# Rescheduling a five-engine pipelined kernel: separate PSUM hand-off for the bias-part transpose, constant loads moved to another queue, weight-magnitude sums split between two engines

A Trainium2 kernel in raw Bass, reviewed for correctness before it was run.

## The reference

~~~python
import numpy as np
import jax
import jax.numpy as jnp
def _softmax(x, axis=-1):
    return jax.nn.softmax(x, axis=axis)
def _gelu(x):
    return jax.nn.gelu(x, approximate=True)
def _silu(x):
    return jax.nn.silu(x)
def _sigmoid(x):
    return jax.nn.sigmoid(x)
def _layernorm(x, axis=-1, eps=1e-05):
    m = jnp.mean(x, axis=axis, keepdims=True)
    v = jnp.var(x, axis=axis, keepdims=True)
    return (x - m) / jnp.sqrt(v + eps)
def _scatter_add(tgt, idx, src, axis=0):
    return tgt.at[idx].add(src)
def _segment_sum(src, seg, n):
    return jax.ops.segment_sum(src, seg, n)
kernel_name = 'mk_xattn_ffn_d1_seqx_r8_071066'
def setup_inputs(seed: int=0):
    np.random.seed(seed)
    _w = jnp.asarray
    def _rec_inputs():
        import jax
        import jax.numpy as jnp
        _rk = jax.random.key(seed)
        x = -0.0002928 + 1 * jax.random.normal(jax.random.fold_in(_rk, 1), (16, 128, 256), jnp.float32)
        _lenS = 128 - jax.random.randint(jax.random.fold_in(_rk, 7), (16,), 0, max(1, 128 // 4) + 1, jnp.int32)
        _lenS2 = 128 - jax.random.randint(jax.random.fold_in(_rk, 8), (16,), 0, max(1, 128 // 4) + 1, jnp.int32)
        fside_S2_0 = -0.00337071 + 1.01897 * jax.random.normal(jax.random.fold_in(_rk, 11), (128,), jnp.float32)
        _ctx_2048P = jax.random.normal(jax.random.fold_in(_rk, 12), (16, 16, 256), jnp.float32)
        _ctx_2048c = jax.random.dirichlet(jax.random.fold_in(_rk, 512), 0.3 * jnp.ones((16,), jnp.float32), (16, 128))
        _ctx_2048t = jnp.einsum('bsk,bkd->bsd', _ctx_2048c, _ctx_2048P)
        _ctx_2048t = _ctx_2048t * jax.lax.rsqrt(jnp.mean(jnp.square(_ctx_2048t)) + 1e-12) * 0.953939
        ctx_2048 = 0.000675642 + 1.00031 * (_ctx_2048t + 0.3 * jax.random.normal(jax.random.fold_in(_rk, 612), (16, 128, 256), jnp.float32))
        return (x, fside_S2_0, ctx_2048)
    x, fside_S2_0, ctx_2048 = _rec_inputs()
    def _L0_xattn_setup():
        import jax, jax.numpy as jnp
        import numpy as np
        key = jax.random.key(seed)
        ks = jax.random.split(key, 5)
        B, D, L, NH = (2, 128, 256, 8)
        H = D // NH
        return {'v': jax.random.normal(ks[0], (B, D, L), jnp.float32), 'k': jax.random.normal(ks[1], (H, L), jnp.float32) * 0.1, 'bias': jax.random.normal(ks[2], (D,), jnp.float32), 'x1': jax.random.normal(ks[3], (B, D, L), jnp.float32), 'x2': jax.random.normal(ks[4], (B, D, L), jnp.float32), 'num_heads': NH}
    _L0_xattn_all = _L0_xattn_setup()
    _L0_xattn_in = {k: v for k, v in _L0_xattn_all.items() if k in ('k',)}
    del _L0_xattn_all
    def _L0_ffn_setup():
        import jax, jax.numpy as jnp
        import numpy as np
        D_MODEL = 256
        HIDDEN = 4 * D_MODEL
        B, S = (2, 512)
        def bit_linear(x, w, b):
            gamma_x = jnp.clip(jnp.max(jnp.abs(x), axis=-1, keepdims=True), 1e-05, None)
            scale_x = 127.0 / gamma_x
            x_dq = jnp.clip(jnp.round(x * scale_x), -128.0, 127.0) / scale_x
            x_ste = x + jax.lax.stop_gradient(x_dq - x)
            gamma_w = jnp.clip(jnp.mean(jnp.abs(w)), 1e-05, None)
            w_dq = jnp.clip(jnp.round(w / gamma_w), -1.0, 1.0) * gamma_w
            w_ste = w + jax.lax.stop_gradient(w_dq - w)
            return jnp.einsum('bsd,hd->bsh', x_ste, w_ste) + b
        key = jax.random.key(seed)
        ks = jax.random.split(key, 7)
        std = 0.02
        return {'x': jax.random.normal(ks[0], (B, S, D_MODEL), dtype=jnp.float32), 'gate_w': jax.random.normal(ks[1], (HIDDEN, D_MODEL), dtype=jnp.float32) * std, 'gate_b': jnp.zeros((HIDDEN,), dtype=jnp.float32), 'val_w': jax.random.normal(ks[2], (HIDDEN, D_MODEL), dtype=jnp.float32) * std, 'val_b': jnp.zeros((HIDDEN,), dtype=jnp.float32), 'out_w': jax.random.normal(ks[3], (D_MODEL, HIDDEN), dtype=jnp.float32) * std, 'out_b': jnp.zeros((D_MODEL,), dtype=jnp.float32)}
    _L0_ffn_all = _L0_ffn_setup()
    _L0_ffn_in = {k: v for k, v in _L0_ffn_all.items() if k in ('gate_w', 'gate_b', 'val_w', 'val_b', 'out_w', 'out_b')}
    del _L0_ffn_all
    return {'x': x, 'fside_S2_0': fside_S2_0, 'ctx_2048': ctx_2048, 'L0_xattn_k': _L0_xattn_in['k'], 'L0_ffn_gate_w': _L0_ffn_in['gate_w'], 'L0_ffn_gate_b': _L0_ffn_in['gate_b'], 'L0_ffn_val_w': _L0_ffn_in['val_w'], 'L0_ffn_val_b': _L0_ffn_in['val_b'], 'L0_ffn_out_w': _L0_ffn_in['out_w'], 'L0_ffn_out_b': _L0_ffn_in['out_b']}
def reference(x, fside_S2_0, ctx_2048, L0_xattn_k, L0_ffn_gate_w, L0_ffn_gate_b, L0_ffn_val_w, L0_ffn_val_b, L0_ffn_out_w, L0_ffn_out_b):
    import jax
    import jax.numpy as jnp
    def _L0_xattn_ref(v, k, bias, x1, x2, num_heads):
        import jax, jax.numpy as jnp
        import numpy as np
        B, D, L = v.shape
        H = D // num_heads
        fft_size = 2 * L
        vr = v.reshape(B, H, num_heads, L)
        x1r = x1.reshape(B, H, num_heads, L)
        x2r = x2.reshape(B, H, num_heads, L)
        kv = vr[:, :, :, None, :] * x2r[:, :, None, :, :]
        k_f = jnp.fft.rfft(k.astype(jnp.float32), n=fft_size)
        y = jnp.fft.irfft(jnp.fft.rfft(kv, n=fft_size) * k_f[None, :, None, None, :], n=fft_size)[..., :L]
        skip = bias.astype(jnp.float32).reshape(H, num_heads)[None, :, :, None, None]
        y = y + kv * skip
        out = jnp.einsum('bhijl,bhil->bhjl', y, x1r)
        return out.reshape(B, D, L)
    def _L0_ffn_ref(x, gate_w, gate_b, val_w, val_b, out_w, out_b):
        import jax, jax.numpy as jnp
        import numpy as np
        D_MODEL = 256
        HIDDEN = 4 * D_MODEL
        B, S = (2, 512)
        def bit_linear(x, w, b):
            gamma_x = jnp.clip(jnp.max(jnp.abs(x), axis=-1, keepdims=True), 1e-05, None)
            scale_x = 127.0 / gamma_x
            x_dq = jnp.clip(jnp.round(x * scale_x), -128.0, 127.0) / scale_x
            x_ste = x + jax.lax.stop_gradient(x_dq - x)
            gamma_w = jnp.clip(jnp.mean(jnp.abs(w)), 1e-05, None)
            w_dq = jnp.clip(jnp.round(w / gamma_w), -1.0, 1.0) * gamma_w
            w_ste = w + jax.lax.stop_gradient(w_dq - w)
            return jnp.einsum('bsd,hd->bsh', x_ste, w_ste) + b
        gate = jax.nn.silu(bit_linear(x, gate_w, gate_b))
        val = bit_linear(x, val_w, val_b)
        return bit_linear(gate * val, out_w, out_b)
    x = x + _L0_xattn_ref(_layernorm(x, axis=-1), L0_xattn_k, fside_S2_0, ctx_2048, ctx_2048, 8)
    x = x + _L0_ffn_ref(_layernorm(x, axis=-1), L0_ffn_gate_w, L0_ffn_gate_b, L0_ffn_val_w, L0_ffn_val_b, L0_ffn_out_w, L0_ffn_out_b)
    return x
_drawn_inputs = setup_inputs
def setup_inputs(seed=0):
    import zlib
    import numpy as np
    out = dict(_drawn_inputs(seed))
    spreads = {'L0_ffn_gate_b': (0.0, 0.8), 'L0_ffn_val_b': (0.0, 0.8), 'L0_ffn_out_b': (0.0, 0.422)}
    factors = {'L0_ffn_gate_w': 8.0, 'L0_ffn_val_w': 8.0, 'L0_ffn_out_w': 8.0}
    for name, (base, spread) in spreads.items():
        noise = np.random.default_rng([zlib.crc32(name.encode()), seed]).standard_normal(out[name].shape)
        drawn = base * np.exp(spread * noise) if base else spread * noise
        out[name] = jnp.asarray(drawn.astype(out[name].dtype))
    for name, factor in factors.items():
        out[name] = (out[name] * factor).astype(out[name].dtype)
    return out
~~~

## The kernel before

This version passed the check below.

~~~python
from contextlib import ExitStack
import concourse.bass as bass
from concourse import mybir
B, D, L = 16, 128, 256
NH = 8
TILES = D // NH
P = 128
HALVES = L // P
PAIRS = B * NH * NH
UNIT = 512
HIDDEN = 4 * L
HCH = HIDDEN // P
LN_EPS = 1e-5
CLIP = 1e-5
QMAX = 127.0
ROUND = float(3 << 22)
OFFSET = 0x3F80
ROUND_BITS = ROUND + OFFSET
FIRST = -3
LAST = TILES + 4
LOOP = (4, TILES - 4)
def build(nc, x_d, c_d, ct_d, toep_d, skip_d, gw_d, vw_d, ow_d, bias_d, ob_d,
          ident_d, blocks_d, out_d):
    f32, bf16, i16 = mybir.dt.float32, mybir.dt.bfloat16, mybir.dt.int16
    ALU, ACT, AX = mybir.AluOpType, mybir.ActivationFunctionType, mybir.AxisListType
    ctx = ExitStack()
    with ctx:
        def sb(name, shape, dt=f32):
            return ctx.enter_context(nc.sbuf_tensor(name, shape, dt))
        def sem(name):
            return ctx.enter_context(nc.semaphore(name))
        x_all = sb("x_all", [P, TILES * L])
        c_all = sb("c_all", [P, TILES * L])
        ct_all = sb("ct_all", [P, TILES * L])
        skip_all = sb("skip_all", [P, TILES])
        toep = sb("toep", [P, 2, L])
        v = sb("v", [P, 2, L])
        xs = sb("xs", [P, L])
        xc = sb("xc", [P, L])
        squares1 = sb("squares1", [P, L])
        squares2 = sb("squares2", [P, L])
        scaled2 = sb("scaled2", [P, L])
        vT = sb("vT", [P, 2, L])
        kv = sb("kv", [P, 2, HALVES * PAIRS])
        vc = sb("vc", [P, 2, L])
        skipsum = sb("skipsum", [P, 2, P])
        x2 = sb("x2", [P, 2, L])
        x2c = sb("x2c", [P, 2, L])
        xq = sb("xq", [P, 2, L])
        xqT = sb("xqT", [P, 2, L], bf16)
        aT = sb("aT", [P, 2, P], bf16)
        scales = sb("scales", [P, 2, 2])
        out_scale = sb("out_scale", [P, 2, 1])
        res = sb("res", [P, 2, L])
        prod = sb("prod", [P, HALVES * PAIRS])
        sum4 = sb("sum4", [P, HALVES * PAIRS // 2])
        sum2 = sb("sum2", [P, HALVES * PAIRS // 4])
        sum1 = sb("sum1", [P, L])
        term = sb("term", [P, 2, L])
        silu_g = sb("silu_g", [P, HIDDEN])
        hid = sb("hid", [P, 2, HIDDEN])
        hq = sb("hq", [P, HIDDEN])
        hqT = sb("hqT", [P, HIDDEN], bf16)
        a_parts = sb("a_parts", [P, P], bf16)
        mean1 = sb("mean1", [P, 1])
        var1 = sb("var1", [P, 1])
        ve1 = sb("ve1", [P, 1])
        rstd1 = sb("rstd1", [P, 1])
        mean2 = sb("mean2", [P, 1])
        var2 = sb("var2", [P, 1])
        ve2 = sb("ve2", [P, 1])
        rstd2 = sb("rstd2", [P, 1])
        xmax = sb("xmax", [P, 1])
        range_x = sb("range_x", [P, 1])
        inv_x = sb("inv_x", [P, 1])
        quant_x = sb("quant_x", [P, 2, 1])
        rest = sb("rest", [P, 2])
        hmax = sb("hmax", [P, 1])
        range_h = sb("range_h", [P, 1])
        inv_h = sb("inv_h", [P, 1])
        quant_h = sb("quant_h", [P, 1])
        ident = sb("ident", [P, P])
        ident16 = sb("ident16", [P, P], bf16)
        ones = sb("ones", [P, P])
        blocks = sb("blocks", [P, P])
        minus_half = sb("minus_half", [P, 1])
        w_raw = sb("w_raw", [P, 3, 2 * HIDDEN])
        w_clip = sb("w_clip", [P, 2 * HIDDEN])
        w_round = sb("w_round", [P, 2 * HIDDEN])
        w_abs = sb("w_abs", [P, 2 * HIDDEN], bf16)
        w_t = sb("w_t", [P, 3, 2 * HIDDEN], bf16)
        w_sums = sb("w_sums", [P, 3])
        gam = sb("gam", [P, 3])
        inv_gam = sb("inv_gam", [P, 3])
        step_gam = sb("step_gam", [P, 3])
        bias_in = sb("bias_in", [P, 16])
        bias = sb("bias", [P, 2, 16])
        bias_parts = sb("bias_parts", [P, 3, 16], bf16)
        bias_rows = sb("bias_rows", [P, 2 * HIDDEN], bf16)
        ob = sb("ob", [P, L])
        def bank(name):
            return ctx.enter_context(nc.psum_tensor(name, [P, UNIT], f32))
        y_bank = [bank("y_a"), bank("y_b"), bank("y_c")]
        Y_OF = ((0, 1, 2, 0), (1, 2, 0, 1))
        Y_FREE = ((-1, 0, 0, 1), (-2, -1, 0, 1))
        g_bank, v_bank = bank("g_bank"), bank("v_bank")
        z_bank = bank("z_bank")
        mix_bank = bank("mix_bank")
        o_bank = bank("o_bank")
        z16 = z_bank[:, :].bitcast(bf16)
        zi16 = z_bank[:, :].bitcast(i16)
        o16 = o_bank[:, :].bitcast(bf16)
        oi16 = o_bank[:, :].bitcast(i16)
        xq16 = xq[:, :, :].rearrange("p u l -> p (u l)").bitcast(bf16)
        hq16 = hq[:, :].bitcast(bf16)
        consts_in = sem("consts_in")
        w_in = [sem(f"w_in{n}") for n in range(3)]
        bias_in_sem = sem("bias_in_sem")
        inputs_in = sem("inputs_in")
        toep_in = [sem("toep_in0"), sem("toep_in1")]
        stored = [sem("stored0"), sem("stored1")]
        setup_ready = sem("setup_ready")
        ident16_ready = sem("ident16_ready")
        wabs_done = sem("wabs_done")
        gam_in_psum = sem("gam_in_psum")
        setup_chain = sem("setup_chain")
        wround_done = sem("wround_done")
        wt_done = sem("wt_done")
        parts_split = sem("parts_split")
        bias_ready = sem("bias_ready")
        rows_zeroed = sem("rows_zeroed")
        var1_ready = sem("var1_ready")
        rstd1_ready = sem("rstd1_ready")
        v_ready = sem("v_ready")
        vT_in_psum = sem("vT_in_psum")
        vT_ready = sem("vT_ready")
        kv_ready = sem("kv_ready")
        skip_ready = sem("skip_ready")
        y_ready = sem("y_ready")
        prod_done = sem("prod_done")
        sum4_done = sem("sum4_done")
        sum2_done = sem("sum2_done")
        sum1_ready = sem("sum1_ready")
        mix_in_psum = sem("mix_in_psum")
        mix_chain = sem("mix_chain")
        x2_ready = sem("x2_ready")
        var2_ready = sem("var2_ready")
        rstd2_ready = sem("rstd2_ready")
        xc_ready = sem("xc_ready")
        mean1_ready = sem("mean1_ready")
        square1_ready = sem("square1_ready")
        x2c_ready = sem("x2c_ready")
        mean2_ready = sem("mean2_ready")
        square2_ready = sem("square2_ready")
        xmax_ready = sem("xmax_ready")
        range_ready = sem("range_ready")
        inv_ready = sem("inv_ready")
        quant_x_ready = sem("quant_x_ready")
        scales_ready = sem("scales_ready")
        split_chain = sem("split_chain")
        parts_ready = sem("parts_ready")
        xb_ready = sem("xb_ready")
        xq_ready = sem("xq_ready")
        xqT_in_psum = sem("xqT_in_psum")
        xqT_ready = sem("xqT_ready")
        gv_in_psum = sem("gv_in_psum")
        silu_done = sem("silu_done")
        hid_done = sem("hid_done")
        hscale_chain = sem("hscale_chain")
        quant_ready = sem("quant_ready")
        oscale_ready = sem("oscale_ready")
        hq_ready = sem("hq_ready")
        hqT_in_psum = sem("hqT_in_psum")
        hqT_ready = sem("hqT_ready")
        out_in_psum = sem("out_in_psum")
        res_ready = sem("res_ready")
        def wait(eng, s, n):
            if not isinstance(n, int) or n > 0:
                eng.wait_ge(s, n)
        def pipeline(eng, step):
            def peeled(ts):
                for t in ts:
                    step(t, t % 2, t // 2, lambda tile: 0 <= tile < TILES)
            peeled(range(FIRST, LOOP[0]))
            with eng.Fori(LOOP[0] // 2, LOOP[1] // 2) as g:
                for u in range(2):
                    step(2 * g + u, u, g, lambda tile: True)
            peeled(range(LOOP[1], LAST))
        def row(all_, t):
            return all_[:, bass.ts(t, L)]
        block = ctx.enter_context(nc.Block())
        @block.sync
        def _(sp):
            def load_pair(g):
                cols = bass.ts(g, 2 * L)
                if not isinstance(g, int) or g > 0:
                    sp.wait_ge(inputs_in, 48 * g)
                sp.dma_start(x_all[:, cols], x_d[:, cols]).then_inc(inputs_in, 16)
                sp.dma_start(ct_all[:, cols], ct_d[:, cols]).then_inc(inputs_in, 16)
                sp.dma_start(c_all[:, cols], c_d[:, cols]).then_inc(inputs_in, 16)
            def load_toep(t, u):
                sp.dma_start(toep[:, u, :], row(toep_d, t)).then_inc(toep_in[u], 16)
            load_pair(0)
            load_toep(0, 0)
            load_toep(1, 1)
            load_pair(1)
            def step(t, u, g, active):
                if active(t - 4):
                    sp.wait_ge(res_ready, t - 3)
                    sp.dma_start(row(out_d, t - 4), res[:, u, :]).then_inc(stored[u], 16)
                if u == 0 and active(t) and active(t + 4):
                    load_pair(g + 2)
                if active(t) and active(t + 2):
                    sp.wait_ge(y_ready, 4 * (t + 1))
                    load_toep(t + 2, u)
                if isinstance(t, int) and t == 0:
                    sp.wait_ge(rows_zeroed, 1)
                    sp.wait_ge(parts_split, 3)
                    for q in range(3):
                        for p in range(3):
                            r = 32 * q + p
                            sp.dma_start(bias_rows[r:r + 1, :].rearrange("o (a c) -> o a c", c=16),
                                         bias_parts[:, q, :]).then_inc(bias_ready, 16)
            pipeline(sp, step)
            for u in range(2):
                sp.wait_ge(stored[u], 16 * (TILES // 2))
        @block.gpsimd
        def _(pool):
            pool.memset(minus_half[:, :], -0.5)
            pool.memset(ones[:, :], 1.0)
            pool.memset(a_parts[:, :], 0.0).then_inc(setup_ready, 1)
            pool.wait_ge(setup_ready, 1)
            def rstd(var, out, ready, done, n):
                wait(pool, ready, n)
                pool.tensor_tensor(out, var, minus_half[:, :], ALU.pow).then_inc(done, 1)
            def kv_half(t, u, half):
                pool.wait_ge(vT_ready, t + 1)
                wait(pool, y_ready, 4 * (t - 1))
                cols = ct_all[:, bass.ds(t * L + half * P, P)]
                o = kv[:, u, half * PAIRS:(half + 1) * PAIRS]
                pool.tensor_tensor(
                    o.rearrange("p (b i j) -> p b i j", i=NH, j=NH),
                    vT[:, u, half * P:(half + 1) * P].rearrange("p (b i) -> p b i", i=NH)
                    .unsqueeze(3).broadcast_to([P, B, NH, NH]),
                    cols.rearrange("p (b j) -> p b j", j=NH)
                    .unsqueeze(2).broadcast_to([P, B, NH, NH]),
                    ALU.mult).then_inc(kv_ready, 1)
            def add_half(t, half):
                pool.wait_ge(prod_done, 4 * t + 2 * (half + 1))
                wait(pool, sum2_done, t)
                src = prod[:, half * PAIRS:(half + 1) * PAIRS].rearrange("p (b s) -> p b s", b=B)
                o = sum4[:, half * PAIRS // 2:(half + 1) * PAIRS // 2]
                pool.tensor_tensor(o.rearrange("p (b s) -> p b s", b=B), src[:, :, 0:32],
                                   src[:, :, 32:64], ALU.add).then_inc(sum4_done, 1)
            def step(t, u, g, active):
                if active(t - 1):
                    add_half(t - 1, 1)
                if active(t + 1):
                    kv_half(t + 1, 1 - u, 0)
                    wait(pool, mix_in_psum, t)
                    pool.wait_ge(v_ready, t + 2)
                    pool.tensor_tensor(vc[:, 1 - u, :], v[:, 1 - u, :], row(c_all, t + 1),
                                       ALU.mult)
                    pool.wait_ge(consts_in, 16 * 4)
                    pool.tensor_tensor(skipsum[:, 1 - u, :], blocks[:, :],
                                       skip_all[:, bass.ds(t + 1, 1)].broadcast_to([P, P]),
                                       ALU.mult).then_inc(skip_ready, 1)
                if active(t):
                    add_half(t, 0)
                if active(t + 3):
                    rstd(ve1[:, :], rstd1[:, :], var1_ready, rstd1_ready, t + 4)
                if active(t - 1):
                    rstd(ve2[:, :], rstd2[:, :], var2_ready, rstd2_ready, t)
                if active(t + 1):
                    kv_half(t + 1, 1 - u, 1)
                if active(t - 1):
                    pool.wait_ge(x2_ready, t)
                    pool.tensor_tensor(row(x_all, t - 1), x2[:, 1 - u, :], ob[:, :],
                                       ALU.add).then_inc(xb_ready, 1)
            pipeline(pool, step)
        @block.scalar
        def _(act):
            act.dma_start(ident[:, :], ident_d).then_inc(consts_in, 16)
            act.dma_start(blocks[:, :], blocks_d).then_inc(consts_in, 16)
            act.dma_start(skip_all[:, :], skip_d).then_inc(consts_in, 16)
            act.dma_start(ob[:, :], ob_d.partition_broadcast(P)).then_inc(consts_in, 16)
            act.dma_start(bias_in[:, :], bias_d).then_inc(bias_in_sem, 16)
            for n, w_d in enumerate((gw_d, vw_d, ow_d)):
                act.dma_start(w_raw[:, n, :], w_d).then_inc(w_in[n], 16)
            act.preload_act_table(ACT.Silu)
            def abs_sum(n):
                act.wait_ge(w_in[n], 16)
                if n > 0:
                    act.wait_ge(wabs_done, n)
                act.activation(w_abs[:, :], w_raw[:, n, :], ACT.Abs,
                               accum_out=w_sums[:, n:n + 1]).then_inc(wabs_done, 1)
            def ternary(n):
                act.wait_ge(wround_done, n + 1)
                act.activation(w_t[:, n, :], w_round[:, :], ACT.Copy, bias=-ROUND)\
                   .then_inc(wt_done, 1)
            def silu(t, u, half):
                act.wait_ge(gv_in_psum, 2 * t + half + 1)
                act.wait_ge(scales_ready, t + 1)
                wait(act, hid_done, 2 * (t - 1) + half + 1)
                act.activation(silu_g[:, half * UNIT:(half + 1) * UNIT], g_bank[:, :], ACT.Silu,
                               scale=scales[:, u, 0:1]).then_inc(silu_done, 1)
            def step(t, u, g, active):
                if active(t - 2):
                    silu(t - 2, u, 0)
                if active(t + 3):
                    act.wait_ge(inputs_in, 48 * (g + 2 + u))
                    wait(act, xc_ready, t + 3)
                if active(t + 2):
                    act.wait_ge(vT_in_psum, t + 3)
                    wait(act, kv_ready, 2 * (t + 1))
                    act.activation(vT[:, u, :], z_bank[:, 0:L], ACT.Copy).then_inc(vT_ready, 1)
                if active(t - 3):
                    act.wait_ge(quant_ready, t - 2)
                    wait(act, hqT_in_psum, t - 3)
                    act.activation(hq[:, :], hid[:, 1 - u, :], ACT.Copy, bias=ROUND_BITS,
                                   scale=quant_h[:, :]).then_inc(hq_ready, 1)
                if active(t + 3):
                    act.activation(xs[:, :], row(x_all, t + 3), ACT.Copy, scale=1.0 / L,
                                   accum_out=mean1[:, :]).then_inc(mean1_ready, 1)
                    act.wait_ge(mean1_ready, t + 4)
                    wait(act, v_ready, t + 3)
                    act.activation(xc[:, :], xs[:, :], ACT.Identity, scale=-float(L),
                                   bias=mean1[:, :]).then_inc(xc_ready, 1)
                    act.wait_ge(xc_ready, t + 4)
                    wait(act, var1_ready, t + 3)
                    act.activation(squares1[:, :], xc[:, :], ACT.Square, scale=L ** -0.5,
                                   accum_out=var1[:, :]).then_inc(square1_ready, 1)
                if active(t - 1):
                    act.wait_ge(x2_ready, t)
                    wait(act, x2c_ready, t - 1)
                    act.activation(scaled2[:, :], x2[:, 1 - u, :], ACT.Copy, scale=1.0 / L,
                                   accum_out=mean2[:, :]).then_inc(mean2_ready, 1)
                    act.wait_ge(mean2_ready, t)
                    wait(act, xq_ready, t - 2)
                    act.activation(x2c[:, 1 - u, :], x2[:, 1 - u, :], ACT.Identity, scale=-1.0,
                                   bias=mean2[:, :]).then_inc(x2c_ready, 1)
                    act.wait_ge(x2c_ready, t)
                    wait(act, var2_ready, t - 1)
                    act.activation(squares2[:, :], x2c[:, 1 - u, :], ACT.Square, scale=L ** -0.5,
                                   accum_out=var2[:, :]).then_inc(square2_ready, 1)
                if active(t - 3):
                    act.wait_ge(hqT_in_psum, t - 2)
                    wait(act, out_in_psum, t - 3)
                    act.activation(hqT[:, :], oi16[:, :], ACT.Copy, bias=-float(OFFSET))\
                       .then_inc(hqT_ready, 1)
                if active(t - 2):
                    silu(t - 2, u, 1)
                if active(t - 1):
                    act.wait_ge(quant_x_ready, t)
                    wait(act, xqT_in_psum, t - 2)
                    act.activation(xq[:, 1 - u, :], x2c[:, 1 - u, :], ACT.Copy, bias=ROUND_BITS,
                                   scale=quant_x[:, 1 - u, :]).then_inc(xq_ready, 1)
                if active(t + 3):
                    act.wait_ge(rstd1_ready, t + 4)
                    wait(act, vT_in_psum, t + 2)
                    wait(act, skip_ready, t + 2)
                    act.activation(v[:, 1 - u, :], xc[:, :], ACT.Copy, scale=rstd1[:, :])\
                       .then_inc(v_ready, 1)
                if active(t - 1):
                    act.wait_ge(xqT_in_psum, t)
                    wait(act, gv_in_psum, 2 * (t - 2))
                    act.activation(xqT[:, 1 - u, :], zi16[:, 2 * L:3 * L], ACT.Copy,
                                   bias=-float(OFFSET))
                    act.activation(aT[:, 1 - u, :], z16[:, 3 * L:3 * L + P], ACT.Copy)\
                       .then_inc(xqT_ready, 1)
                if isinstance(t, int) and t == -3:
                    act.wait_ge(consts_in, 16 * 4)
                    act.activation(ident16[:, :], ident[:, :], ACT.Copy).then_inc(ident16_ready, 1)
                if isinstance(t, int) and t < 0:
                    abs_sum(t + 3)
                if isinstance(t, int) and 0 <= t < 3:
                    ternary(t)
            pipeline(act, step)
        @block.vector
        def _(dve):
            def eps1(t):
                dve.wait_ge(square1_ready, t + 1)
                dve.tensor_scalar(ve1[:, :], var1[:, :], LN_EPS, None, ALU.add)\
                   .then_inc(var1_ready, 1)
            def product(t, u, unit):
                half, part = unit // 2, unit % 2
                dve.wait_ge(y_ready, 4 * t + unit + 1)
                wait(dve, sum4_done, 2 * (t - 1) + half + 1)
                c = ct_all[:, bass.ds(t * L + half * P + part * P // 2, P // 2)]
                o = prod[:, unit * UNIT:(unit + 1) * UNIT]
                dve.tensor_tensor(
                    o.rearrange("p (s j) -> p s j", j=NH),
                    y_bank[Y_OF[u][unit]][:, :].rearrange("p (s j) -> p s j", j=NH),
                    c.unsqueeze(2).broadcast_to([P, P // 2, NH]),
                    ALU.mult).then_inc(prod_done, 1)
            def fold4(t):
                dve.wait_ge(sum4_done, 2 * t + 2)
                s4 = sum4[:, :].rearrange("p (b s) -> p b s", s=32)
                dve.tensor_tensor(sum2[:, :].rearrange("p (b s) -> p b s", s=16),
                                  s4[:, :, 0:16], s4[:, :, 16:32], ALU.add)\
                   .then_inc(sum2_done, 1)
            def fold2(t):
                dve.wait_ge(sum2_done, t + 1)
                wait(dve, mix_in_psum, t)
                s2 = sum2[:, :].rearrange("p (b s) -> p b s", s=16)
                dve.tensor_tensor(sum1[:, :].rearrange("p (b s) -> p b s", s=8),
                                  s2[:, :, 0:8], s2[:, :, 8:16], ALU.add).then_inc(sum1_ready, 1)
            def mixed(t, u):
                dve.wait_ge(mix_in_psum, t + 1)
                dve.tensor_tensor(term[:, 0, :], mix_bank[:, L:2 * L], row(c_all, t), ALU.mult)\
                   .then_inc(mix_chain, 1)
                dve.tensor_tensor(term[:, 1, :], row(x_all, t), mix_bank[:, 0:L], ALU.subtract)\
                   .then_inc(mix_chain, 1)
                dve.wait_ge(mix_chain, 2 * t + 2)
                wait(dve, x2c_ready, t - 1)
                wait(dve, xb_ready, t - 1)
                dve.tensor_tensor(x2[:, u, :], term[:, 1, :], term[:, 0, :], ALU.subtract)\
                   .then_inc(x2_ready, 1)
            def eps2(t):
                dve.wait_ge(square2_ready, t + 1)
                dve.tensor_scalar(ve2[:, :], var2[:, :], LN_EPS, None, ALU.add)\
                   .then_inc(var2_ready, 1)
            def max_x(t, u):
                dve.wait_ge(x2c_ready, t + 1)
                dve.tensor_reduce(xmax[:, :], x2c[:, u, :], AX.X, ALU.max,
                                  apply_absolute_value=True).then_inc(xmax_ready, 1)
            def scale_x(t, u):
                dve.wait_ge(xmax_ready, t + 1)
                dve.wait_ge(rstd2_ready, t + 1)
                dve.tensor_scalar(range_x[:, :], xmax[:, :], rstd2[:, :], CLIP, ALU.mult, ALU.max)\
                   .then_inc(range_ready, 1)
                dve.wait_ge(range_ready, t + 1)
                dve.reciprocal(inv_x[:, :], range_x[:, :]).then_inc(inv_ready, 1)
                wait(dve, oscale_ready, t - 1)
                dve.tensor_scalar(scales[:, u, :], step_gam[:, 0:2], range_x[:, :], None,
                                  ALU.mult).then_inc(scales_ready, 1)
                dve.wait_ge(inv_ready, t + 1)
                dve.tensor_scalar(quant_x[:, u, :], inv_x[:, :], rstd2[:, :], -QMAX,
                                  ALU.mult, ALU.mult).then_inc(quant_x_ready, 1)
            part_cols = a_parts[:, :].rearrange("p (q s) -> p q s", s=32)
            def take_part(t, n):
                if n == 0:
                    wait(dve, xqT_in_psum, t)
                    src, done = inv_x[:, :], split_chain
                else:
                    dve.wait_ge(split_chain, 4 * t + 2 * n)
                    src, done = rest[:, n - 1:n], (split_chain if n < 2 else parts_ready)
                dve.tensor_copy(part_cols[:, 0:3, n], src.broadcast_to([P, 3])).then_inc(done, 1)
            def take_rest(t, n):
                dve.wait_ge(split_chain, 4 * t + 2 * n + 1)
                src = inv_x[:, :] if n == 0 else rest[:, 0:1]
                dve.tensor_tensor(rest[:, n:n + 1], src, a_parts[:, n:n + 1], ALU.subtract)\
                   .then_inc(split_chain, 1)
            def hidden(t, u, half):
                dve.wait_ge(silu_done, 2 * t + half + 1)
                wait(dve, hq_ready, t - 1)
                cols = slice(half * UNIT, (half + 1) * UNIT)
                dve.tensor_tensor(hid[:, u, cols], v_bank[:, :], silu_g[:, cols], ALU.mult)\
                   .then_inc(hid_done, 1)
            def max_hidden(t, u):
                dve.wait_ge(hid_done, 2 * t + 2)
                dve.tensor_reduce(hmax[:, :], hid[:, u, :], AX.X, ALU.max,
                                  apply_absolute_value=True).then_inc(hscale_chain, 1)
            def range_hidden(t, u):
                dve.wait_ge(hscale_chain, 3 * t + 1)
                dve.tensor_scalar(range_h[:, :], hmax[:, :], scales[:, u, 1:2], CLIP,
                                  ALU.mult, ALU.max).then_inc(hscale_chain, 1)
            def invert_hidden(t):
                dve.wait_ge(hscale_chain, 3 * t + 2)
                dve.reciprocal(inv_h[:, :], range_h[:, :]).then_inc(hscale_chain, 1)
            def quant_hidden(t, u):
                dve.wait_ge(hscale_chain, 3 * t + 3)
                wait(dve, hq_ready, t)
                dve.tensor_scalar(quant_h[:, :], inv_h[:, :], scales[:, u, 1:2], QMAX,
                                  ALU.mult, ALU.mult).then_inc(quant_ready, 1)
                wait(dve, res_ready, t - 1)
                dve.tensor_scalar(out_scale[:, u, :], range_h[:, :], step_gam[:, 2:3], None,
                                  ALU.mult).then_inc(oscale_ready, 1)
            def result(t, u, g):
                dve.wait_ge(out_in_psum, t + 1)
                dve.wait_ge(oscale_ready, t + 1)
                dve.wait_ge(xb_ready, t + 1)
                wait(dve, stored[u], 16 * g)
                dve.scalar_tensor_tensor(res[:, u, :], o_bank[:, 0:L], out_scale[:, u, :],
                                         row(x_all, t), ALU.mult, ALU.add).then_inc(res_ready, 1)
            count = [0]
            def then(ins):
                count[0] += 1
                ins.then_inc(setup_chain, 1)
                dve.wait_ge(setup_chain, count[0])
            def weight_scales():
                dve.wait_ge(gam_in_psum, 1)
                then(dve.tensor_scalar(gam[:, :], o_bank[:, 0:3], 1.0 / (L * HIDDEN), CLIP,
                                       ALU.mult, ALU.max))
                then(dve.reciprocal(inv_gam[:, :], gam[:, :]))
                then(dve.tensor_scalar(step_gam[:, :], gam[:, :], 1.0 / QMAX, None, ALU.mult))
            def ternary_weights(ns):
                for n in ns:
                    wait(dve, wt_done, n)
                    then(dve.tensor_scalar(w_clip[:, :], w_raw[:, n, :], inv_gam[:, n:n + 1], 1.0,
                                           ALU.mult, ALU.min))
                    dve.tensor_scalar(w_round[:, :], w_clip[:, :], -1.0, ROUND, ALU.max, ALU.add)\
                       .then_inc(wround_done, 1)
                    dve.wait_ge(wround_done, n + 1)
            def split_bias():
                dve.wait_ge(bias_in_sem, 16)
                for n in range(2):
                    rows = slice(n * P // 2, (n + 1) * P // 2)
                    then(dve.tensor_scalar(bias[rows, 0, :], bias_in[rows, :],
                                           inv_gam[rows, n:n + 1], QMAX, ALU.mult, ALU.mult))
                for q in range(3):
                    if q > 0:
                        dve.wait_ge(parts_split, q)
                        then(dve.tensor_tensor(bias[:, q % 2, :], bias[:, 1 - q % 2, :],
                                               bias_parts[:, q - 1, :], ALU.subtract))
                    dve.tensor_copy(bias_parts[:, q, :], bias[:, q % 2, :])\
                       .then_inc(parts_split, 1)
            dve.memset(bias_rows[:, :].bitcast(f32), 0.0).then_inc(rows_zeroed, 1)
            def step(t, u, g, active):
                if active(t - 3):
                    max_hidden(t - 3, 1 - u)
                if active(t - 1):
                    fold4(t - 1)
                if active(t - 3):
                    range_hidden(t - 3, 1 - u)
                if active(t):
                    product(t, u, 0)
                if active(t - 3):
                    invert_hidden(t - 3)
                if active(t - 1):
                    fold2(t - 1)
                if active(t - 3):
                    quant_hidden(t - 3, 1 - u)
                if active(t - 2):
                    hidden(t - 2, u, 0)
                if active(t - 4):
                    result(t - 4, u, g - 2)
                if active(t):
                    product(t, u, 1)
                if active(t - 1):
                    mixed(t - 1, 1 - u)
                if active(t):
                    product(t, u, 2)
                if active(t - 1):
                    max_x(t - 1, 1 - u)
                if active(t + 3):
                    eps1(t + 3)
                if active(t - 1):
                    eps2(t - 1)
                    scale_x(t - 1, 1 - u)
                    take_part(t - 1, 0)
                    take_rest(t - 1, 0)
                    take_part(t - 1, 1)
                    take_rest(t - 1, 1)
                    take_part(t - 1, 2)
                if active(t - 2):
                    hidden(t - 2, u, 1)
                if active(t):
                    product(t, u, 3)
                if isinstance(t, int) and t == 0:
                    weight_scales()
                    split_bias()
                    ternary_weights([0])
                if isinstance(t, int) and t == 1:
                    ternary_weights([1])
                if isinstance(t, int) and t == 2:
                    ternary_weights([2])
            pipeline(dve, step)
        @block.tensor
        def _(pe):
            pe.wait_ge(consts_in, 16 * 4)
            pe.wait_ge(setup_ready, 1)
            def conv(t, u, g, unit):
                half, part = unit // 2, unit % 2
                if unit == 0:
                    pe.wait_ge(toep_in[u], 16 * (g + 1))
                if part == 0:
                    pe.wait_ge(kv_ready, 2 * t + 1 + half)
                wait(pe, prod_done, 4 * t + Y_FREE[u][unit])
                bank_ = y_bank[Y_OF[u][unit]]
                k = kv[:, u, :].rearrange("p (m s) -> p m s", m=HALVES)
                cols = slice(part * UNIT, (part + 1) * UNIT)
                if half == 1:
                    pe.matmul(bank_[:, :], toep[:, u, P:2 * P], k[:, 0, cols],
                              start=True, stop=False)
                pe.matmul(bank_[:, :], toep[:, u, 0:P], k[:, half, cols],
                          start=(half == 0), stop=True).then_inc(y_ready, 1)
            def transpose_v(t, u):
                pe.wait_ge(v_ready, t + 1)
                wait(pe, xqT_ready, t - 3)
                wait(pe, vT_ready, t)
                for half in range(HALVES):
                    mm = pe.transpose(z_bank[:, half * P:(half + 1) * P],
                                      v[:, u, half * P:(half + 1) * P], ident[:, :])
                mm.then_inc(vT_in_psum, 1)
            def mix(t, u):
                pe.wait_ge(sum1_ready, t + 1)
                pe.wait_ge(skip_ready, t + 1)
                wait(pe, x2_ready, t)
                for half in range(HALVES):
                    pe.transpose(mix_bank[:, half * P:(half + 1) * P],
                                 sum1[:, half * P:(half + 1) * P], ident[:, :])
                pe.matmul(mix_bank[:, L:2 * L], skipsum[:, u, :], vc[:, u, :],
                          start=True, stop=True).then_inc(mix_in_psum, 1)
            def transpose_xq(t, u, vt_count):
                pe.wait_ge(xq_ready, t + 1)
                pe.wait_ge(parts_ready, t + 1)
                pe.wait_ge(ident16_ready, 1)
                wait(pe, vT_ready, vt_count)
                wait(pe, xqT_ready, t)
                for half in range(HALVES):
                    first = 2 * (u * L + half * P)
                    pe.transpose(z16[:, 2 * L + half * P:2 * L + (half + 1) * P],
                                 xq16[:, first:first + 2 * P:2], ident16[:, :])
                pe.transpose(z16[:, 3 * L:3 * L + P], a_parts[:, :], ident16[:, :])\
                  .then_inc(xqT_in_psum, 1)
            def gate_val(t, u, half):
                pe.wait_ge(xqT_ready, t + 1)
                wait(pe, silu_done, 2 * t + half)
                wait(pe, hid_done, 2 * t + half)
                for n, bank_ in enumerate((g_bank, v_bank)):
                    for c in range(HALVES):
                        first = c * HIDDEN + half * UNIT
                        pe.matmul(bank_[:, :], xqT[:, u, c * P:(c + 1) * P],
                                  w_t[:, n, first:first + UNIT], start=(c == 0), stop=False)
                    first = n * HIDDEN + half * UNIT
                    mm = pe.matmul(bank_[:, :], aT[:, u, :], bias_rows[:, first:first + UNIT],
                                   start=False, stop=True)
                mm.then_inc(gv_in_psum, 1)
            def transpose_hq(t):
                pe.wait_ge(hq_ready, t + 1)
                wait(pe, res_ready, t)
                for c in range(HCH):
                    mm = pe.transpose(o16[:, c * P:(c + 1) * P],
                                      hq16[:, 2 * c * P:2 * (c + 1) * P:2], ident16[:, :])
                mm.then_inc(hqT_in_psum, 1)
            def project(t):
                pe.wait_ge(hqT_ready, t + 1)
                for c in range(HCH):
                    mm = pe.matmul(o_bank[:, 0:L], hqT[:, c * P:(c + 1) * P],
                                   w_t[:, 2, c * L:(c + 1) * L],
                                   start=(c == 0), stop=(c == HCH - 1))
                mm.then_inc(out_in_psum, 1)
            def step(t, u, g, active):
                if active(t):
                    conv(t, u, g, 0)
                if active(t - 2):
                    if isinstance(t, int) and t == 2:
                        pe.wait_ge(wt_done, 2)
                        pe.wait_ge(bias_ready, 16 * 9)
                    gate_val(t - 2, u, 0)
                if active(t):
                    conv(t, u, g, 1)
                if active(t + 2):
                    transpose_v(t + 2, u)
                if active(t - 1):
                    mix(t - 1, 1 - u)
                if active(t):
                    conv(t, u, g, 2)
                if active(t - 3):
                    transpose_hq(t - 3)
                if active(t - 2):
                    gate_val(t - 2, u, 1)
                if active(t):
                    conv(t, u, g, 3)
                if active(t - 3):
                    if isinstance(t, int) and t == 3:
                        pe.wait_ge(wt_done, 3)
                    project(t - 3)
                if active(t - 1):
                    transpose_xq(t - 1, 1 - u, t + 3 if active(t + 2) else TILES)
                if isinstance(t, int) and t == -1:
                    pe.wait_ge(wabs_done, 3)
                    pe.matmul(o_bank[:, 0:3], ones[:, :], w_sums[:, :], start=True, stop=True)\
                      .then_inc(gam_in_psum, 1)
            pipeline(pe, step)
def kernel(x, fside_S2_0, ctx_2048, L0_xattn_k, L0_ffn_gate_w, L0_ffn_gate_b, L0_ffn_val_w,
           L0_ffn_val_b, L0_ffn_out_w, L0_ffn_out_b):
    import numpy as np
    import concourse.bacc as bacc
    from concourse.bass_utils import run_bass_kernel_spmd
    def rows(a):
        a = np.asarray(a).reshape(B, TILES, NH, L)
        return np.ascontiguousarray(a.transpose(0, 2, 1, 3).reshape(P, TILES * L))
    def columns(a):
        a = np.asarray(a).reshape(B, TILES, NH, HALVES, P)
        return np.ascontiguousarray(a.transpose(4, 1, 3, 0, 2).reshape(P, TILES * L))
    def weights(w):
        w = np.asarray(w)
        n = w.shape[0]
        return np.ascontiguousarray(w.reshape(n, -1, P).transpose(2, 1, 0).reshape(P, -1))
    def toeplitz(k):
        k = np.asarray(k)
        padded = np.concatenate([np.zeros((TILES, P), k.dtype), k], axis=1)
        shifted = np.lib.stride_tricks.sliding_window_view(padded, L, axis=1)[:, P:0:-1]
        return np.ascontiguousarray(shifted.transpose(1, 0, 2).reshape(P, TILES * L))
    skip = np.asarray(fside_S2_0).reshape(TILES, NH)
    arrays = {
        "x": rows(x), "c": rows(ctx_2048), "ct": columns(ctx_2048),
        "toep": toeplitz(L0_xattn_k),
        "skip": np.ascontiguousarray(np.tile(skip.T, (B, 1))),
        "gw": weights(L0_ffn_gate_w), "vw": weights(L0_ffn_val_w), "ow": weights(L0_ffn_out_w),
        "bias": np.concatenate([np.asarray(L0_ffn_gate_b), np.asarray(L0_ffn_val_b)])
        .reshape(P, 16),
        "ob": np.asarray(L0_ffn_out_b),
        "ident": np.eye(P, dtype=np.float32),
        "blocks": np.kron(np.eye(B, dtype=np.float32), np.ones((NH, NH), np.float32)),
    }
    nc = bacc.Bacc("TRN2", target_bir_lowering=False, num_devices=1)
    arrays = {f"in_{n}": a for n, a in arrays.items()}
    args = [nc.dram_tensor(n, a.shape, mybir.dt.from_np(a.dtype), kind="ExternalInput").ap()
            for n, a in arrays.items()]
    out = nc.dram_tensor("out", (P, TILES * L), mybir.dt.float32, kind="ExternalOutput").ap()
    build(nc, *args, out)
    r = run_bass_kernel_spmd(nc, [arrays], core_ids=[0])
    got = r.results[0]["out"].reshape(B, NH, TILES, L)
    return np.ascontiguousarray(got.transpose(0, 2, 1, 3).reshape(B, D, L))
~~~

## The change

The change shortens the critical path of each pipeline step. The transpose of the split reciprocal scale (`a_parts`) leaves `transpose_xq` and becomes `transpose_parts`, with its own semaphores `aT_in_psum` and `aT_ready`. The quantised activations can then be transposed before the parts are ready, and the gate and value matmuls start before `aT` is copied. Constant loads move from the scalar queue to the sync queue, two of the three weight-magnitude sums move to the vector engine, and several vector, scalar and pool operations are reordered so that the next consumer is served sooner.

~~~diff
--- before.py
+++ after.py
@@ -162,8 +162,10 @@
         xb_ready = sem("xb_ready")
         xq_ready = sem("xq_ready")
         xqT_in_psum = sem("xqT_in_psum")
         xqT_ready = sem("xqT_ready")
+        aT_in_psum = sem("aT_in_psum")
+        aT_ready = sem("aT_ready")
         gv_in_psum = sem("gv_in_psum")
         silu_done = sem("silu_done")
         hid_done = sem("hid_done")
         hscale_chain = sem("hscale_chain")
@@ -200,10 +202,15 @@
                 sp.dma_start(c_all[:, cols], c_d[:, cols]).then_inc(inputs_in, 16)
             def load_toep(t, u):
                 sp.dma_start(toep[:, u, :], row(toep_d, t)).then_inc(toep_in[u], 16)
             load_pair(0)
+            sp.dma_start(ident[:, :], ident_d).then_inc(consts_in, 16)
             load_toep(0, 0)
+            sp.dma_start(blocks[:, :], blocks_d).then_inc(consts_in, 16)
+            sp.dma_start(skip_all[:, :], skip_d).then_inc(consts_in, 16)
             load_toep(1, 1)
+            sp.dma_start(ob[:, :], ob_d.partition_broadcast(P)).then_inc(consts_in, 16)
+            sp.dma_start(bias_in[:, :], bias_d).then_inc(bias_in_sem, 16)
             load_pair(1)
             def step(t, u, g, active):
                 if active(t - 4):
                     sp.wait_ge(res_ready, t - 3)
@@ -266,12 +273,12 @@
                                        skip_all[:, bass.ds(t + 1, 1)].broadcast_to([P, P]),
                                        ALU.mult).then_inc(skip_ready, 1)
                 if active(t):
                     add_half(t, 0)
+                if active(t - 1):
+                    rstd(ve2[:, :], rstd2[:, :], var2_ready, rstd2_ready, t)
                 if active(t + 3):
                     rstd(ve1[:, :], rstd1[:, :], var1_ready, rstd1_ready, t + 4)
-                if active(t - 1):
-                    rstd(ve2[:, :], rstd2[:, :], var2_ready, rstd2_ready, t)
                 if active(t + 1):
                     kv_half(t + 1, 1 - u, 1)
                 if active(t - 1):
                     pool.wait_ge(x2_ready, t)
@@ -279,20 +286,13 @@
                                        ALU.add).then_inc(xb_ready, 1)
             pipeline(pool, step)
         @block.scalar
         def _(act):
-            act.dma_start(ident[:, :], ident_d).then_inc(consts_in, 16)
-            act.dma_start(blocks[:, :], blocks_d).then_inc(consts_in, 16)
-            act.dma_start(skip_all[:, :], skip_d).then_inc(consts_in, 16)
-            act.dma_start(ob[:, :], ob_d.partition_broadcast(P)).then_inc(consts_in, 16)
-            act.dma_start(bias_in[:, :], bias_d).then_inc(bias_in_sem, 16)
+            act.preload_act_table(ACT.Silu)
             for n, w_d in enumerate((gw_d, vw_d, ow_d)):
                 act.dma_start(w_raw[:, n, :], w_d).then_inc(w_in[n], 16)
-            act.preload_act_table(ACT.Silu)
             def abs_sum(n):
                 act.wait_ge(w_in[n], 16)
-                if n > 0:
-                    act.wait_ge(wabs_done, n)
                 act.activation(w_abs[:, :], w_raw[:, n, :], ACT.Abs,
                                accum_out=w_sums[:, n:n + 1]).then_inc(wabs_done, 1)
             def ternary(n):
                 act.wait_ge(wround_done, n + 1)
@@ -305,8 +305,12 @@
                 act.activation(silu_g[:, half * UNIT:(half + 1) * UNIT], g_bank[:, :], ACT.Silu,
                                scale=scales[:, u, 0:1]).then_inc(silu_done, 1)
             def step(t, u, g, active):
                 if active(t - 2):
+                    act.wait_ge(aT_in_psum, t - 1)
+                    wait(act, gv_in_psum, 2 * (t - 3))
+                    act.activation(aT[:, u, :], z16[:, 3 * L:3 * L + P], ACT.Copy)\
+                       .then_inc(aT_ready, 1)
                     silu(t - 2, u, 0)
                 if active(t + 3):
                     act.wait_ge(inputs_in, 48 * (g + 2 + u))
                     wait(act, xc_ready, t + 3)
@@ -342,15 +346,15 @@
                     act.wait_ge(x2c_ready, t)
                     wait(act, var2_ready, t - 1)
                     act.activation(squares2[:, :], x2c[:, 1 - u, :], ACT.Square, scale=L ** -0.5,
                                    accum_out=var2[:, :]).then_inc(square2_ready, 1)
+                if active(t - 2):
+                    silu(t - 2, u, 1)
                 if active(t - 3):
                     act.wait_ge(hqT_in_psum, t - 2)
                     wait(act, out_in_psum, t - 3)
                     act.activation(hqT[:, :], oi16[:, :], ACT.Copy, bias=-float(OFFSET))\
                        .then_inc(hqT_ready, 1)
-                if active(t - 2):
-                    silu(t - 2, u, 1)
                 if active(t - 1):
                     act.wait_ge(quant_x_ready, t)
                     wait(act, xqT_in_psum, t - 2)
                     act.activation(xq[:, 1 - u, :], x2c[:, 1 - u, :], ACT.Copy, bias=ROUND_BITS,
@@ -364,16 +368,14 @@
                 if active(t - 1):
                     act.wait_ge(xqT_in_psum, t)
                     wait(act, gv_in_psum, 2 * (t - 2))
                     act.activation(xqT[:, 1 - u, :], zi16[:, 2 * L:3 * L], ACT.Copy,
-                                   bias=-float(OFFSET))
-                    act.activation(aT[:, 1 - u, :], z16[:, 3 * L:3 * L + P], ACT.Copy)\
-                       .then_inc(xqT_ready, 1)
+                                   bias=-float(OFFSET)).then_inc(xqT_ready, 1)
                 if isinstance(t, int) and t == -3:
                     act.wait_ge(consts_in, 16 * 4)
                     act.activation(ident16[:, :], ident[:, :], ACT.Copy).then_inc(ident16_ready, 1)
-                if isinstance(t, int) and t < 0:
-                    abs_sum(t + 3)
+                if isinstance(t, int) and t == -1:
+                    abs_sum(0)
                 if isinstance(t, int) and 0 <= t < 3:
                     ternary(t)
             pipeline(act, step)
         @block.vector
@@ -439,9 +441,9 @@
                                   ALU.mult, ALU.mult).then_inc(quant_x_ready, 1)
             part_cols = a_parts[:, :].rearrange("p (q s) -> p q s", s=32)
             def take_part(t, n):
                 if n == 0:
-                    wait(dve, xqT_in_psum, t)
+                    wait(dve, aT_in_psum, t)
                     src, done = inv_x[:, :], split_chain
                 else:
                     dve.wait_ge(split_chain, 4 * t + 2 * n)
                     src, done = rest[:, n - 1:n], (split_chain if n < 2 else parts_ready)
@@ -487,8 +489,12 @@
             def then(ins):
                 count[0] += 1
                 ins.then_inc(setup_chain, 1)
                 dve.wait_ge(setup_chain, count[0])
+            def abs_sum(n):
+                dve.wait_ge(w_in[n], 16)
+                dve.tensor_reduce(w_sums[:, n:n + 1], w_raw[:, n, :], AX.X, ALU.add,
+                                  apply_absolute_value=True).then_inc(wabs_done, 1)
             def weight_scales():
                 dve.wait_ge(gam_in_psum, 1)
                 then(dve.tensor_scalar(gam[:, :], o_bank[:, 0:3], 1.0 / (L * HIDDEN), CLIP,
                                        ALU.mult, ALU.max))
@@ -546,18 +552,24 @@
                 if active(t + 3):
                     eps1(t + 3)
                 if active(t - 1):
                     eps2(t - 1)
+                if active(t - 2):
+                    hidden(t - 2, u, 1)
+                if active(t - 1):
                     scale_x(t - 1, 1 - u)
                     take_part(t - 1, 0)
+                if active(t):
+                    product(t, u, 3)
+                if active(t - 1):
                     take_rest(t - 1, 0)
                     take_part(t - 1, 1)
                     take_rest(t - 1, 1)
                     take_part(t - 1, 2)
-                if active(t - 2):
-                    hidden(t - 2, u, 1)
-                if active(t):
-                    product(t, u, 3)
+                if isinstance(t, int) and t == -1:
+                    abs_sum(1)
+                if isinstance(t, int) and t == 0:
+                    abs_sum(2)
                 if isinstance(t, int) and t == 0:
                     weight_scales()
                     split_bias()
                     ternary_weights([0])
@@ -586,9 +598,9 @@
                 pe.matmul(bank_[:, :], toep[:, u, 0:P], k[:, half, cols],
                           start=(half == 0), stop=True).then_inc(y_ready, 1)
             def transpose_v(t, u):
                 pe.wait_ge(v_ready, t + 1)
-                wait(pe, xqT_ready, t - 3)
+                wait(pe, aT_ready, t - 3)
                 wait(pe, vT_ready, t)
                 for half in range(HALVES):
                     mm = pe.transpose(z_bank[:, half * P:(half + 1) * P],
                                       v[:, u, half * P:(half + 1) * P], ident[:, :])
@@ -603,27 +615,32 @@
                 pe.matmul(mix_bank[:, L:2 * L], skipsum[:, u, :], vc[:, u, :],
                           start=True, stop=True).then_inc(mix_in_psum, 1)
             def transpose_xq(t, u, vt_count):
                 pe.wait_ge(xq_ready, t + 1)
-                pe.wait_ge(parts_ready, t + 1)
                 pe.wait_ge(ident16_ready, 1)
                 wait(pe, vT_ready, vt_count)
-                wait(pe, xqT_ready, t)
+                wait(pe, aT_ready, t)
                 for half in range(HALVES):
                     first = 2 * (u * L + half * P)
-                    pe.transpose(z16[:, 2 * L + half * P:2 * L + (half + 1) * P],
-                                 xq16[:, first:first + 2 * P:2], ident16[:, :])
+                    mm = pe.transpose(z16[:, 2 * L + half * P:2 * L + (half + 1) * P],
+                                      xq16[:, first:first + 2 * P:2], ident16[:, :])
+                mm.then_inc(xqT_in_psum, 1)
+            def transpose_parts(t):
+                pe.wait_ge(parts_ready, t + 1)
+                pe.wait_ge(xqT_ready, t + 1)
                 pe.transpose(z16[:, 3 * L:3 * L + P], a_parts[:, :], ident16[:, :])\
-                  .then_inc(xqT_in_psum, 1)
+                  .then_inc(aT_in_psum, 1)
             def gate_val(t, u, half):
-                pe.wait_ge(xqT_ready, t + 1)
                 wait(pe, silu_done, 2 * t + half)
                 wait(pe, hid_done, 2 * t + half)
                 for n, bank_ in enumerate((g_bank, v_bank)):
                     for c in range(HALVES):
                         first = c * HIDDEN + half * UNIT
                         pe.matmul(bank_[:, :], xqT[:, u, c * P:(c + 1) * P],
                                   w_t[:, n, first:first + UNIT], start=(c == 0), stop=False)
+                if half == 0:
+                    pe.wait_ge(aT_ready, t + 1)
+                for n, bank_ in enumerate((g_bank, v_bank)):
                     first = n * HIDDEN + half * UNIT
                     mm = pe.matmul(bank_[:, :], aT[:, u, :], bias_rows[:, first:first + UNIT],
                                    start=False, stop=True)
                 mm.then_inc(gv_in_psum, 1)
@@ -647,8 +664,9 @@
                 if active(t - 2):
                     if isinstance(t, int) and t == 2:
                         pe.wait_ge(wt_done, 2)
                         pe.wait_ge(bias_ready, 16 * 9)
+                    transpose_parts(t - 2)
                     gate_val(t - 2, u, 0)
                 if active(t):
                     conv(t, u, g, 1)
                 if active(t + 2):
@@ -668,9 +686,9 @@
                         pe.wait_ge(wt_done, 3)
                     project(t - 3)
                 if active(t - 1):
                     transpose_xq(t - 1, 1 - u, t + 3 if active(t + 2) else TILES)
-                if isinstance(t, int) and t == -1:
+                if isinstance(t, int) and t == 0:
                     pe.wait_ge(wabs_done, 3)
                     pe.matmul(o_bank[:, 0:3], ones[:, :], w_sums[:, :], start=True, stop=True)\
                       .then_inc(gam_in_psum, 1)
             pipeline(pe, step)
~~~

## The check

The check is the build for the chip, then a run in the instruction-level simulator with its race detector on. The run must end, and the outputs must be finite and agree with the reference within bounds. The ways it can end:

A. it passes
B. a data race: two accesses to the same memory (SBUF, PSUM or DRAM) that nothing orders, a PSUM bank conflict among them
C. a semaphore race: a wait that different increments can meet, or an increment or clear that is not ordered with a wait and can change what the wait sees
D. deadlock or hang: instructions wait on each other for ever, whether the build finds the cycle, the simulator stops, or the run times out
E. NaN or inf turns up in an output or on the way
F. wrong values: finite, but they differ from the reference by more than the check allows
G. a read of memory that was never written or still holds another tile's data, or an access out of bounds
H. the build refuses the kernel: no space, an operand or instruction that the hardware rules do not allow, or a check of the builder such as low-precision accumulation
I. the chip stops the program with an error

## The review, before the run

Write t for the step. TILES is 16 and steps run from -3 to 19, with the loop covering 4 to 11.

**z_bank (riskiest).** One bank holds vT, xqT and aT. PE writes it and ACT reads it, so each PE write must follow every earlier ACT read. PE order in step t is parts(t-2), v(t+2), xq(t-1).
- parts(t-2) waits `xqT_ready` ≥ t-1, so the xqT read of tile t-2 is over. The earlier vT and aT reads were covered by `transpose_xq` one step before.
- v(t+2) has `wait(pe, aT_ready, t - 3)` on its own index. That is t-1, so aT of tile t-2 has been read.
- xq(t-1) waits `vT_ready` ≥ t+3 (16 in the tail) and `aT_ready` ≥ t-1, so both reads of this step are over.
- The first uses hold: v(3) and xq(0) in step 1 need no aT, and v(4) in step 2 waits for 1, which ACT gives in step 2. The tail ends with parts(15) in step 17, which needs `xqT_ready` 16 from ACT step 16.

**aT.** ACT writes `aT[:, u, :]` for tile t-2, the parity `gate_val(t - 2, u, ...)` reads. Reuse waits `gv_in_psum` ≥ 2(t-3), both halves of tile t-4. Half 0 waits `aT_ready` ≥ t-1, and half 1 follows it on PE.

**xqT.** `gate_val` lost its `xqT_ready` wait, but `transpose_parts` makes the same wait just before it on PE.

**a_parts.** DVE rewrites it for tile t-1 after `wait(dve, aT_in_psum, t)`, that is ≥ t-1, so the transpose of tile t-2 is done. `split_chain` still gains 4 per tile, matching 4t+1 to 4t+4.

**quant_x.** `take_part` no longer waits on the xq transpose. Reuse is still ordered: x2c of tile t-1 waits `xq_ready` ≥ t-2, and DVE waits `x2c_ready` before it writes.

**Deadlock, step t.**
- PE parts need DVE and ACT of step t-1. ACT then copies aT, PE finishes half 0, and silu 0 and hidden 0 follow.
- ACT now runs silu half 1 before hqT. It needs gate_val half 1, which PE issues after `transpose_hq` and before `project`, so `project` waiting for hqT closes no cycle.
- DVE's hidden half 1, now ahead of `scale_x`, needs that silu. The silu needs mixed(t-1), the hq copy and conv 2, all fed by earlier DVE work.
- Pool's rstd2 before rstd1 needs eps2, which needs ACT's squares2. Neither needs rstd1 of this step.
- product 3 needs conv 3, which needs `prod_done` ≥ 4t+1 from product 0.

**Setup.** `wabs_done` gets one increment from ACT (step -1) and two from DVE (steps -1 and 0). The only wait is `pe.wait_ge(wabs_done, 3)` at the end of PE step 0, so all three are required. The partial ACT wait is gone, rightly, since `w_abs` is now written once. DVE runs abs_sum(2) before `weight_scales` waits for the matmul, so there is no cycle. SP issues load_pair(2) and load_toep(2) before it blocks on `parts_split`. ternary(1) ends ACT step 1, and PE needs it in step 2.

**Constants.** Four DMAs still add 16 each, and every waiter asks for 64. SP issues them before its first wait, in load_pair(1). `bias_in_sem` is separate.

**PSUM groups.** g and v are now open together, but in different banks, so one start does not clear the other's bits (the Trainium skill, PSUM page). The final increment sits on the last matmul, and matmuls finish in order.

**ve1/rstd1.** The next squares1 follows v of the previous tile through `wait(act, v_ready, t + 3)`.

**Numerics.** The vector sum is fp32 over 2048 values. `apply_absolute_value` is already used with max on the inputs. Only the last bits of gamma move, so a ternary flip is unlikely. fp32 output gives no low-precision complaint.

**Uninitialised reads.** The transpose of the full 128×128 `a_parts` fills everything aT reads. The pool memset precedes `rstd2_ready`, which DVE has waited for.

Least trust: the three-way rotation of z_bank, because one count off by one there can be a bank conflict. The counts agree in prologue, loop and tail.

Chances: A 90%, B 3%, C 1.5%, D 2%, E 0.5%, F 1.5%, G 0.5%, H 1%, I 0%.

Forecast: A

## The result

The version passed the check.

## Which parts matter

Each of these was run through the same check:

- the change without its part at lines 283 to 346 (from `act.dma_start(ident[:, :], ident_d).then_inc(consts_in, 16)`) of the kernel before: failed with a data race ("RaceCondition: Single-core race (core 0) / WRITE(ident) without proper synchronization with prior op WRITE(ident) that updates consts_in to 16, but this WRITE only waited on consts_in >= 0. Both are SDMA packets (numbered per (queue, engine) ring, over the whole run, in the order their producers registered them): prior is packets on HWDGE queue of Activation (qActDynamicHW) engines 0,1,2,3,4,5,6,7,8,9,10,11,12,13,14,15 (#0 on engine 0); current is packets on HWDGE queue of SP (qSPDynamicHW) engines 0,1,2,3,4,5,6,7,8,9,10,11,12,13,14,15 (#3 on engine 0): ")

## Why

The version passed. One run with a part left out was shown; everything else below rests on reading the code.

**Constants, decided by a run.** The change adds `sp.dma_start(ident[:, :], ident_d).then_inc(consts_in, 16)` on SP and deletes the same load on ACT. Without the part that starts at that ACT line, both queues write `ident`. The detector reported "WRITE(ident) without proper synchronization with prior op WRITE(ident)". It names the SP packet "#3 on engine 0", which fits the code: `load_pair(0)` issues three DMAs before it. With the deletion, each constant has one writer, four DMAs raise `consts_in` to 64, and every waiter asks for `16 * 4`. SP reaches them before its first wait, in `load_pair(1)`.

**z_bank.** PE writes three regions that ACT reads. In step t, PE's order is `transpose_parts(t - 2)`, `transpose_v(t + 2, u)`, `transpose_xq(t - 1, ...)`.
- The parts transpose waits `pe.wait_ge(xqT_ready, t + 1)` with its own index, so the xqT read of tile t-2 has ended.
- `wait(pe, aT_ready, t - 3)` in `transpose_v` is a wait for t-1 when called with t+2, so the aT read of tile t-2 has ended.
- `transpose_xq` waits for that same aT count and for `vT_ready` at t+3 (TILES in the tail).

The slip to fear is dropping the `xqT_ready` wait from `transpose_parts`. PE could then write the bank while ACT reads it. `gate_val`, which lost its own wait, would also have nothing to order it after the `xqT` copy. Not run.

**a_parts.** The read of tile t-2 is now in PE step t, and DVE rewrites the buffer in its own step t. `wait(dve, aT_in_psum, t)` in `take_part` orders the two. Had it stayed on `xqT_in_psum`, that wait could have been met before the parts transpose ran. The rewrite would then be ordered through `hidden(t - 2, u, 0)`, earlier in the same DVE step: its silu needs the `gate_val` half that waits for `aT_ready`. The direct wait makes the order independent of that chain. Not run.

**aT and xqT.** ACT overwrites `aT[:, u, :]` after `wait(act, gv_in_psum, 2 * (t - 3))`, which is both halves of tile t-4, the previous tenant. `gate_val` half 0 waits `pe.wait_ge(aT_ready, t + 1)`, and half 1 follows it on PE.

**Setup cycle.** `wabs_done` reaches 3 from one ACT increment in step -1 and DVE increments in steps -1 and 0. DVE's `abs_sum(2)` comes after `product(t, u, 0)` to `product(t, u, 3)` of step 0, which need the convolutions of PE step 0. So the PE matmul had to move from `t == -1` to `t == 0`. Left in step -1, PE would wait for `wabs_done` 3 before issuing those convolutions, DVE would wait for them, and neither could move. Not run. In the version as written, `abs_sum(2)` also precedes `weight_scales`, which waits for that matmul.

**Reordered halves.** DVE's `hidden(t - 2, u, 1)` now precedes `scale_x`. It needs ACT's second silu, which needs PE's `gate_val` half 1. PE issues that after `transpose_hq` and before `project`, so of PE's work `hqT_ready` gates `project`, which comes later. What stands before that half needs from DVE work that DVE issues earlier, such as `quant_hidden` and `mixed`.

**PSUM groups.** The g and v groups are open together but in different banks, and each starts with `start=(c == 0)`.

**Not settled.** The failing run's message shows one race. Its span also takes in the place where the aT copy is added, so it does not test that copy or its semaphores. No run isolates the pool swap, the DVE reorder or the split weight sums. No run gives the error margin or any gain in speed.

## On a chip

The Trainium skill's PSUM page says that two engines on one bank and quadrant at the same time raise an error and can corrupt data, so the semaphores around `z_bank` must also hold under chip timing; by the code they order every pair. A simulator pass measures no such timing, and nothing shown says whether the reorder is faster.

## The review in hindsight

The forecast of A was right. The deciding step was the count of `z_bank` hand-offs with each call's own index: `wait(pe, aT_ready, t - 3)` read as t-1 for `transpose_v(t + 2, u)`, together with the `xqT_ready` wait that `transpose_parts` makes on behalf of `gate_val`. The check of `wabs_done`, one increment from ACT and two from DVE against a wait for 3, closed the setup.

There are two small gaps. The review says there is no cycle because `abs_sum(2)` precedes `weight_scales`, but does not say that the matmul's move to step 0 is itself needed. DVE's last sum stands behind products that need PE step 0. For the constants it counted increments and SP's first wait, but did not note that adding the SP loads is safe only because the ACT loads are deleted. The run with that part left out failed on exactly this point. Neither gap changes the result.

## What to carry to other kernels

When a load moves from one queue to another, check that the old one is gone: the run with both loads in place failed with two unordered writes to `ident`. When one hand-off through a PSUM bank is split into two, re-derive for every later writer of that bank which semaphore now proves the last read, using each call's own tile index. The Trainium skill's PSUM page is the reason to guard by bank and quadrant and not by address.
